# A change to a kernel

A Trainium2 kernel in raw Bass. Each change is traced through the code before it is run; then its result is given, and at the end why.

## The inputs

From the reference program:

~~~python
kernel_name = 'mk_early_fusion_embed_d2_tok_img1024_r4_03e2ab'
~~~

The reference program's inputs, by name, type and shape:

~~~text
x: float32 [16, 256, 256, 1]
x_txt: int32 [16, 32]
L0_tok_Wa: float32 [1024, 1]
L0_tok_ba: float32 [1]
L0_tok_Wd1: float32 [3072, 3]
L0_tok_bd1: float32 [3]
L0_tok_Wd2: float32 [12288, 3]
L0_tok_bd2: float32 [3]
L0_tok_Wd3: float32 [49152, 3]
L0_tok_bd3: float32 [3]
L0_txt_weight: float32 [50257, 256]
L0_txt_lora_A: float32 [50257, 8]
L0_txt_lora_B: float32 [8, 256]
L0_attn_Wq: float32 [256, 1024]
L0_attn_bq: float32 [1024]
L0_attn_Wk: float32 [256, 1024]
L0_attn_bk: float32 [1024]
L0_attn_Wv: float32 [256, 1024]
L0_attn_bv: float32 [1024]
L0_attn_Wo: float32 [1024, 256]
L0_attn_bo: float32 [256]
L0_ffn_g1: float32 [256]
L0_ffn_Wq: float32 [256, 256]
L0_ffn_Wdkv: float32 [256, 128]
L0_ffn_Wuk: float32 [128, 256]
L0_ffn_Wuv: float32 [128, 256]
L0_ffn_Wo: float32 [256, 256]
L0_ffn_g2: float32 [256]
L0_ffn_gate_w: float32 [256, 8]
L0_ffn_w1: float32 [8, 256, 512]
L0_ffn_w2: float32 [8, 512, 256]
L1_attn_U: float32 [256, 32]
L1_ffn_gate_w: float32 [256, 16]
L1_ffn_gate_b: float32 [16]
L1_ffn_ew1: float32 [16, 256, 512]
L1_ffn_ew3: float32 [16, 256, 512]
L1_ffn_ew2: float32 [16, 512, 256]
L1_ffn_sw1: float32 [2, 256, 512]
L1_ffn_sw3: float32 [2, 256, 512]
L1_ffn_sw2: float32 [2, 512, 256]
~~~

## The kernel

This version passes the check below. Parts that the changes do not touch are left out, as marked.

~~~python
from contextlib import ExitStack
import concourse.bass as bass
import numpy as np
from concourse import mybir
ALU = mybir.AluOpType
ACT = mybir.ActivationFunctionType
AX = mybir.AxisListType
F32 = mybir.dt.float32
F32R = mybir.dt.float32r
BF16 = mybir.dt.bfloat16
I32 = mybir.dt.int32
B, IMG, TXT, D = 16, 256, 32, 256
# ... lines 13 to 19 left out
BANK = 512
# ... lines 21 to 37 left out
    def link(self, ins):
        ins.then_inc(self.sem, 1)
        self.n += 1
        self.eng.wait_ge(self.sem, self.n)
# ... lines 42 to 46 left out
    def link(self, ins):
        ins.then_inc(self.tally.sem, 1)
        self.n += 1
        assert self.n <= self.tally.per
        self.eng.wait_ge(self.tally.sem, self.tally.now(self.b, self.n))
# ... lines 52 to 69 left out
def stage_front(nc, A, keep, sem, sb, pb):
# ... lines 71 to 93 left out
    tok_id = sb("tok_id", [128, 4], I32)
# ... lines 95 to 113 left out
    with nc.Block() as block:
        @block.sync
        def _(sp):
            for t in range(NI):
                sp.dma_start(xt[:, t], x_rows[t * 128:(t + 1) * 128]).then_inc(img_in[t], 16)
            for lv, name in enumerate(("L0_tok_Wd3", "L0_tok_Wd2", "L0_tok_Wd1")):
# ... lines 120 to 146 left out
        def _(pool):
# ... lines 148 to 153 left out
            pool.affine_select(out=same_image[:, :, :], in_=same_image[:, :, :], compare_op=ALU.is_ge, fill=0.0, base=0,
                               pattern=[[-32, 4], [0, 32]], channel_multiplier=1).then_inc(same_done, 1)
            pool.wait_ge(same_done, 2)
            pool.affine_select(out=same_image[:, :, :], in_=same_image[:, :, :], compare_op=ALU.is_ge, fill=0.0, base=31,
# ... lines 158 to 181 left out
        def _(dve):
# ... lines 183 to 219 left out
            ch.link(dve.tensor_tensor(z[:, :, :], p_sum[:, 0:NI * 10].rearrange("p (t n) -> p t n", n=10),
                                      bias[:, :].unsqueeze(1).to_broadcast([128, NI, 10]), ALU.add))
            bands = z[:, :, 0:9].rearrange("p t (l k) -> p t l k", k=3)
            ch.link(dve.tensor_reduce(zm[:, :, :], bands, AX.X, ALU.max))
            for t in range(NI):
                last = dve.tensor_tensor(z[:, t, 0:9].rearrange("p (l k) -> p l k", k=3),
                                         z[:, t, 0:9].rearrange("p (l k) -> p l k", k=3),
                                         zm[:, t].unsqueeze(2).to_broadcast([128, 3, 3]), ALU.subtract)
            ch.link(last)
# ... lines 229 to 234 left out
            for t in range(NI):
                for lv in range(3):
                    last = dve.tensor_scalar(wt[:, t, 3 * lv:3 * lv + 3], z[:, t, 3 * lv:3 * lv + 3],
                                             zs[:, t, lv:lv + 1], 0.25 ** (lv + 1), ALU.mult, ALU.mult)
            ch.link(last)
            ch.link(dve.tensor_scalar(wt[:, :, 9], zs[:, :, 3], 1 / 64, None, ALU.mult))
            ch.link(dve.tensor_scalar(nwt[:, :, :], wt[:, :, :], -1.0, None, ALU.mult))
            def synthesise(src, lv, t, dst, cols):
# ... lines 243 to 250 left out
                for u, s in ((0, wt), (1, nwt)):
                    dve.scalar_tensor_tensor(out=lo[:, :, u], in0=h_, scalar=w(s, 0), in1=v3(src), op0=ALU.mult, op1=ALU.add)
                    last = dve.scalar_tensor_tensor(out=hi[:, :, u], in0=d_, scalar=w(s, 2), in1=v3(vv[:, 0:n]), op0=ALU.mult, op1=ALU.add)
                ch.link(last)
# ... lines 255 to 272 left out
class Heads:
# ... lines 274 to 296 left out
    def steps(self, b, step):
# ... lines 298 to 329 left out
    def pe_steps(self, pe, b, claim, q, k, v, ident, extra=None, late=None):
# ... lines 331 to 339 left out
        self.steps(b, step)
    def act_exps(self, act, b, hd):
        wait(act, self.turned, b, hd - 1)
        for j in range(NJ):
            wait(act, self.max_done, b, NJ * hd + j + 1)
            act.activation(self.prob[:, hd % 2, j], self.scores(hd, j), ACT.Exp, bias=self.neg_max[:, hd % 2, j:j + 1],
                           accum_out=self.row_sum[:, hd % 2, j:j + 1]).then_inc(self.exp_done.sem, 1)
# ... lines 347 to 351 left out
    def act_steps(self, act, b, extra=None):
# ... lines 353 to 359 left out
        self.steps(b, step)
# ... lines 361 to 371 left out
    def pool_steps(self, pool, b, late=None):
# ... lines 373 to 376 left out
        self.steps(b, step)
# ... lines 378 to 397 left out
    def dve_steps(self, dve, b, out, extra=None, late=None):
# ... lines 399 to 409 left out
        self.steps(b, step)
class CausalHeads:
# ... lines 412 to 434 left out
    def steps(self, b, step):
# ... lines 436 to 471 left out
    def pe_steps(self, pe, b, claim, q, k, v, ident, mask, extra=None, late=None):
# ... lines 473 to 481 left out
        self.steps(b, step)
# ... lines 483 to 498 left out
    def act_steps(self, act, b, extra=None, late=None):
# ... lines 500 to 508 left out
        self.steps(b, step)
# ... lines 510 to 514 left out
    def dve_divide(self, dve, b, g, bank, to):
# ... lines 516 to 521 left out
        dve.tensor_tensor(to, z[:, :, :, 0:w], inv.to_broadcast([TR, NJ, 4, w]), ALU.mult).then_inc(self.z_done.sem, 1)
    def dve_first(self, dve):
        self.dve_max(dve, -1, self.nh)
    def dve_steps(self, dve, b, extra=None, late=None):
# ... lines 526 to 531 left out
        self.steps(b, step)
# ... lines 533 to 542 left out
def join(*steps):
    def all_of_them(eng, b):
        for step in steps:
# ... lines 546 to 587 left out
def stage_attention(nc, A, keep, sem, sb, pb):
    h, ident = keep["h"], keep["ident"]
    NH, HD = 16, 64
# ... lines 591 to 610 left out
    LEAD = 2
    steps = range(LEAD, NH + LEAD)
    k_at = {hd: (hd + 4) // 2 for hd in steps if hd % 2 == 0}
    q_at = {hd: (hd + 3) // 2 for hd in steps if hd % 2}
    v_at = {hd: (hd + 1) // 4 for hd in steps if hd % 4 == 3}
    X_AT = NH - 5
    out_at = {hd: (hd - 5) // 4 for hd in steps if hd % 4 == 1}
    order = []
    for hd in steps:
# ... lines 620 to 650 left out
    halves = (slice(0, 2), slice(2, NJ))
# ... lines 652 to 667 left out
    with nc.Block() as block:
        @block.sync
        def _(sp):
# ... lines 671 to 690 left out
            for i in range(parts):
                sp.wait_ge(k_low.sem, i * KE * B // parts + 1)
                sp.dma_start(xs[:, some * i:some * i + some], zero[:, :, :].to_broadcast([128, some, D])).then_inc(xs_zeroed, 16)
# ... lines 694 to 723 left out
        def _(act):
            for i, (name, w, k, scale) in enumerate(raws):
# ... lines 726 to 735 left out
            def q_parts(m):
                def parts(act, b):
                    wait(act, q_full, b, m + 1)
                    for i in range(2):
                        r = slice(HD * i, HD * i + HD)
# ... lines 741 to 767 left out
        def _(pe):
            parts = lambda t, *at: tuple(t[(slice(None), p, *at)] for p in range(2))
# ... lines 770 to 778 left out
            def project(n, w, full, m):
                def pair(pe, b):
# ... lines 781 to 784 left out
                    for k in range(KD):
                        mm = matmul3(pe, ring.bank(u)[:, 0:S], parts(w, k, slice(128 * (m % KE), 128 * (m % KE) + 128)), parts(x_t, k),
# ... lines 787 to 791 left out
            def project_v(g):
                def values(pe, b):
                    cols = slice(4 * HD * (g % KV), 4 * HD * (g % KV) + 4 * HD)
                    for i, tiles in enumerate(halves):
                        u = at_use("v", g, i)
                        ring.claim(pe, b, u)
                        for n, j in enumerate(range(NJ)[tiles]):
                            for k in range(KD):
                                mm = matmul3(pe, ring.bank(u)[0:TR, 4 * HD * n:4 * HD * n + 4 * HD], parts(x_t, k, slice(TR * j, TR * j + TR)),
# ... lines 801 to 824 left out
            def output(g):
                def part_of_result(pe, b):
                    wait(pe, heads.heads_out, b, 2 * g + 2)
                    for i, tiles in enumerate(halves):
                        u = at_use("o", g, i)
                        ring.claim(pe, b, u)
                        for n, j in enumerate(range(NJ)[tiles]):
# ... lines 832 to 857 left out
        def _(dve):
# ... lines 859 to 869 left out
            def q_parts(m):
                def parts(dve, b):
                    wait(dve, q_high, b, m + 1)
                    for i in range(2):
                        r = slice(HD * i, HD * i + HD)
                        other = slice(HD * (1 - i), HD * (1 - i) + HD)
# ... lines 876 to 885 left out
            for i, (name, w, k, scale) in enumerate(raws):
# ... lines 887 to 890 left out
            for parity in range(2):
                for part in range(2):
                    dve.tensor_copy(v[:, parity, part, :, :, 1].rearrange("p j i d -> p (j i) d"),
                                    zero[0:TR, :, 0:HD].to_broadcast([TR, 4 * NJ, HD])).then_inc(v_zeroed, 1)
# ... lines 895 to 905 left out
            def add(g):
                def parts(dve, b):
                    wait(dve, h_done, b, 2 * g)
                    for i, tiles in enumerate(halves):
# ... lines 910 to 930 left out
def stage_latent(nc, A, keep, sem, sb, pb):
    h, rows, ident, arrive = keep["h"], keep["rows"], keep["ident"], keep["arrive"]
    NH, HD, HP = 16, 16, 32
    KE = NH * HP // 128
    NE = 8
# ... lines 936 to 970 left out
    LEAD = 8
# ... lines 972 to 1006 left out
    halves = (slice(0, 2), slice(2, NJ))
# ... lines 1008 to 1035 left out
    with nc.Block() as block:
# ... lines 1037 to 1047 left out
        def _(pool):
            pool.memset(low_of[:, :], -1.0).then_inc(padded, 1)
            pool.wait_ge(padded, 1)
            pool.affine_select(out=low_of[:, :], in_=low_of[:, :], compare_op=ALU.is_ge, fill=0.0, base=-HD,
                               pattern=[[-HP, 4]], channel_multiplier=1).then_inc(padded, 1)
            pool.wait_ge(padded, 2)
            pool.affine_select(out=low_of[:, :], in_=low_of[:, :], compare_op=ALU.is_ge, fill=0.0, base=HP - 1,
# ... lines 1055 to 1059 left out
            pool.affine_select(out=mask[:, :], in_=mask[:, :], compare_op=ALU.is_ge, fill=NEG, base=0,
# ... lines 1061 to 1095 left out
        def _(act):
            act.sem_inc(t_t_done.sem, t_t_done.ahead)
            act.sem_inc(heads.out_done.sem, heads.out_done.ahead)
            def mean_squares(src, to, at, src_done, done):
                for j in range(NJ):
                    act.wait_ge(src_done.sem, at(src_done, j + 1))
                    act.activation(squares[:, j:j + 1], src(j), ACT.Square, scale=D ** -0.5,
                                   accum_out=to[:, j:j + 1]).then_inc(done.sem, 1)
# ... lines 1104 to 1147 left out
        def _(pe):
# ... lines 1149 to 1162 left out
            parts = lambda t, *at: tuple(t[(slice(None), p, *at)] for p in range(2))
# ... lines 1164 to 1170 left out
            def project_q(m):
                def project(pe, b):
                    u = at_use("q", m)
                    claim(pe, b, u)
                    m4 = slice(128 * (m % KE), 128 * (m % KE) + 128)
# ... lines 1176 to 1179 left out
            def project_k(m):
                def project(pe, b):
# ... lines 1182 to 1184 left out
                    m4 = slice(128 * (m % KE), 128 * (m % KE) + 128)
                    matmul3(pe, ring.bank(u)[:, 0:S], parts(wuk, m4), parts(c_t), True, True).then_inc(k_full.sem, 1)
                return project
            def project_v(m):
                def project(pe, b):
                    u = at_use("v", m)
                    claim(pe, b, u)
                    cols = slice(128 * (m % 2), 128 * (m % 2) + 128)
                    for j in range(NJ):
                        mm = matmul3(pe, ring.bank(u)[0:TR, 128 * j:128 * j + 128], parts(c_t, slice(TR * j, TR * j + TR)), parts(wuv, cols),
# ... lines 1195 to 1211 left out
            def result(pe, b):
                wait(pe, o_t_done, b, KD)
                for i, tiles in enumerate(halves):
                    u = at_use("o", i)
                    ring.claim(pe, b, u)
                    for n, j in enumerate(range(NJ)[tiles]):
# ... lines 1218 to 1280 left out
        def _(dve):
# ... lines 1282 to 1299 left out
            for hd in range(0, NH, 4):
                dve.tensor_copy(q_t[:, hd:hd + 4], t_t[:, 0:1].to_broadcast([128, 4, S])).then_inc(weights_padded, 1)
# ... lines 1302 to 1322 left out
            def q_stack(m):
                def stack(dve, b):
# ... lines 1325 to 1329 left out
                    for i in range(4):
                        r = slice(HP * i, HP * i + HP)
# ... lines 1332 to 1404 left out
class Arrivals:
    NE = 8
    def __init__(self, sb):
# ... lines 1408 to 1411 left out
        self.until = sb("arr_until", [TR, NJ + 1, self.NE], F32)
# ... lines 1413 to 1416 left out
        self.slot_now = sb("arr_slot_now", [TR, 2, NJ], I32)
# ... lines 1418 to 1421 left out
    def wide(self, a):
        return a.unsqueeze(2).to_broadcast([TR, NJ, self.NE])
    def each(self, a):
        return a.unsqueeze(1).to_broadcast([TR, NJ, self.NE])
    def pool_consts(self, pool, done, seen):
# ... lines 1427 to 1434 left out
        pool.memset(self.until[:, :, :], 0.0).then_inc(done, 1)
        pool.memset(self.tri[:, :], 1.0).then_inc(seen, 1)
        pool.wait_ge(seen, 1)
        pool.affine_select(out=self.tri[:, :], in_=self.tri[:, :], compare_op=ALU.is_gt, fill=0.0, base=0,
                           pattern=[[1, TR]], channel_multiplier=-1).then_inc(done, 1)
    def dve_pick(self, dve, ch, src, top, to):
        ch.link(dve.tensor_reduce(top, src[:, :, :], AX.X, ALU.max))
        ch.link(dve.tensor_tensor(self.pick[:, :, :], src[:, :, :], self.wide(top), ALU.is_ge))
        ch.link(dve.tensor_tensor(self.pick[:, :, :], self.pick[:, :, :], self.each(self.rank[:, :]), ALU.mult))
        ch.link(dve.tensor_reduce(self.best[:, :], self.pick[:, :, :], AX.X, ALU.max))
        ch.link(dve.tensor_tensor(to[:, :, :], self.pick[:, :, :], self.wide(self.best[:, :]), ALU.is_equal))
# ... lines 1446 to 1448 left out
        ch.link(dve.scalar_tensor_tensor(out=self.work[:, :, :], in0=self.first[:, :, :], scalar=NEG, in1=self.logits[:, :, :],
                                         op0=ALU.mult, op1=ALU.add))
        self.dve_pick(dve, ch, self.work, self.top[:, 1, slot(b)], self.second)
    def pool_mask(self, pool, ch):
        ch.link(pool.tensor_tensor(self.mask[:, :, :], self.first[:, :, :], self.second[:, :, :], ALU.add))
        ch.link(pool.tensor_tensor(self.until[:, 0], self.until[:, NJ], self.zero[:, :], ALU.add))
        for j in range(NJ):
            ch.link(pool.tensor_tensor(self.until[:, j + 1], self.until[:, j], self.mask[:, j], ALU.add))
    def pe_places(self, pe, bank):
        n = NJ * self.NE
        pe.matmul(bank[0:TR, 0:n], self.tri[:, :], self.mask[:, :, :], start=True, stop=False)
        return pe.matmul(bank[0:TR, 0:n], self.ones[0:TR, 0:TR], self.until[:, 0:NJ], start=False, stop=True)
# ... lines 1461 to 1463 left out
    def pool_slots(self, pool, ch, b):
        for i, chosen in enumerate((self.first, self.second)):
# ... lines 1466 to 1478 left out
class Experts:
    def __init__(self, nc, sem, sb, pb, name, tile_rows, turns, per_set, gated, fixed=False, n_raw=2, n_x=2):
# ... lines 1481 to 1489 left out
        self.w = [sb(f"{name}_w{p}", [128, sets, 2, *shape], F32R) for p, shape in enumerate(shapes)]
# ... lines 1491 to 1534 left out
    def prepared(self, b, i):
        if self.fixed:
            return ()
        last = isinstance(b, int) and b == self.turns - 1
# ... lines 1539 to 1542 left out
        return [(s, p) for s, p in parts if not (last and s >= 2)]
# ... lines 1544 to 1561 left out
        before = len(self.pieces) * s + p - len(self.raw)
# ... lines 1563 to 1588 left out
    def pe_up(self, pe, b, i, c):
# ... lines 1590 to 1597 left out
        cols = slice(128 * c, 128 * c + 128)
# ... lines 1599 to 1631 left out
    def pe_down(self, pe, b, i, j):
# ... lines 1633 to 1638 left out
        at = slice(self.r * j, self.r * (j + 1))
# ... lines 1640 to 1770 left out
def pool_scatter(pool, slots, rows, dram, limit, done, done_slots):
    if done_slots:
        pool.wait_ge(done_slots[0], done_slots[1])
    for t in range(NT):
        for i in range(2):
            pool.indirect_dma_start(dram, bass.IndirectOffsetOnAxis(ap=slots[:, i, t:t + 1], axis=0), rows[:, t], None,
                                    bounds_check=limit, oob_is_err=False).then_inc(done, 16)
    pool.wait_ge(done, 16 * 2 * NT)
class Combine:
# ... lines 1780 to 1784 left out
    def pool_gather(self, pool, batch, ys, count):
        u = count % self.bufs
        if count >= self.bufs:
            pool.wait_ge(self.added.sem, 2 * NJ * (count - self.bufs + 1))
# ... lines 1789 to 1803 left out
def stage_experts0(nc, A, keep, sem, sb, pb):
    rows, ident, arrive = keep["rows"], keep["ident"], keep["arrive"]
    NE, R = 8, 128
    N = 3 * R
    NC = 2 * NTOK // N + NE
# ... lines 1809 to 1811 left out
    w_row = sb("w_row", [128, NC + 2], I32)
    w_row_now = sb("w_row_now", [128, 2, 2], I32)
    x_row = sb("x_row", [1, NC + 2], I32)
# ... lines 1815 to 1818 left out
    with ExitStack() as inner:
        sb1 = lambda name, shape, dt: inner.enter_context(nc.sbuf_tensor(name, shape, dt))
# ... lines 1821 to 1828 left out
        passed = sb1("passed", [128, NC + 2, NE], F32)
        taken = sb1("taken", [128, NC + 2, NE], F32)
        shift = sb1("shift", [128, NE], F32)
# ... lines 1832 to 1837 left out
        with nc.Block() as block:
# ... lines 1839 to 1860 left out
            def _(pe):
                pe.wait_ge(chosen, 1)
                arrive.pe_places(pe, p_place)
                pe.matmul(p_total[:, 0:NE], arrive.ones[0:TR, :], arrive.until[:, NJ], start=True, stop=True).then_inc(counted, 1)
            @block.vector
            def _(dve):
# ... lines 1867 to 1876 left out
                ch.link(dve.tensor_tensor(filled[:, :, :], p_total[:, 0:NE].unsqueeze(2).to_broadcast([128, NE, MOST]),
                                          bound[:, :].unsqueeze(1).to_broadcast([128, NE, MOST]), ALU.is_gt))
# ... lines 1879 to 1881 left out
                ch.link(dve.tensor_tensor(passed[:, :, :], chunk_id[:, :].unsqueeze(2).to_broadcast(wide),
                                          chunks_until[:, :].unsqueeze(1).to_broadcast(wide), ALU.is_ge))
                dve.tensor_tensor(taken[:, :, :], passed[:, :, :], n_chunks[:, :].unsqueeze(1).to_broadcast(wide), ALU.mult)
                ch.link(dve.tensor_reduce(of_chunk[:, :], passed[:, :, :], AX.X, ALU.add))
                ch.link(dve.tensor_reduce(first_of[:, :], taken[:, :, :], AX.X, ALU.add))
                ch.link(dve.tensor_tensor(first_of[:, :], chunk_id[:, :], first_of[:, :], ALU.subtract))
                ch.link(dve.scalar_tensor_tensor(out=first_of[:, :], in0=of_chunk[:, :], scalar=float(MOST), in1=first_of[:, :],
                                                 op0=ALU.mult, op1=ALU.add))
                ch.link(dve.tensor_scalar(x_row[:, :], first_of[0:1, :], float(N), None, ALU.mult))
                ch.link(dve.tensor_scalar(of_chunk[:, :], of_chunk[:, :], float(NE - 1), 128.0, ALU.min, ALU.mult))
                ch.link(dve.tensor_scalar(w_row[:, :], of_chunk[:, :], part_id[:, 0:1], None, ALU.add))
                ch.link(dve.tensor_tensor(shift[:, :], chunks_until[:, :], n_chunks[:, :], ALU.subtract))
                ch.link(dve.scalar_tensor_tensor(out=shift[0:TR, :], in0=shift[0:TR, :], scalar=float(N), in1=arrive.region[:, :],
                                                 op0=ALU.mult, op1=ALU.subtract))
                dve.tensor_copy(step[0:TR, 0:1], shift[0:TR, 0:1])
                ch.link(dve.tensor_tensor(step[0:TR, 1:NE], shift[0:TR, 1:NE], shift[0:TR, 0:NE - 1], ALU.subtract))
                dve.wait_ge(slots_done, 1)
                for e in range(NE):
                    last = dve.tensor_scalar(part[:, e], arrive.rows_of_all[:, :, :], float(e * REGION0), step[0:TR, e:e + 1], ALU.is_ge, ALU.mult)
                ch.link(last)
# ... lines 1902 to 1907 left out
    with ExitStack() as inner:
        sb2 = lambda name, shape, dt: inner.enter_context(nc.sbuf_tensor(name, shape, dt))
        pb2 = lambda name, shape, dt: inner.enter_context(nc.psum_tensor(name, shape, dt))
        ex = Experts(nc, sem, sb2, pb2, "ex0", R, NC // 2, 1, False, n_raw=4)
# ... lines 1912 to 1958 left out
def stage_distance(nc, A, keep, sem, sb, pb):
    h, rows, ident, logits = keep["h"], keep["rows"], keep["ident"], keep["logits1"]
    R, NE = 32, 16
# ... lines 1962 to 1994 left out
    with nc.Block() as block:
# ... lines 1996 to 2026 left out
        def _(act):
# ... lines 2028 to 2038 left out
            def exps(at):
                for j in range(NJ):
                    act.wait_ge(max_done.sem, at(max_done, j + 1))
                    act.activation(prob[:, j], p_s[j][:, 0:S], ACT.Exp, bias=neg_max[:, j:j + 1],
                                   accum_out=row_sum[:, j:j + 1]).then_inc(exp_done.sem, 1)
# ... lines 2044 to 2050 left out
            def apply_and_route(b, last=False):
                if not last:
# ... lines 2053 to 2064 left out
            apply_and_route(B - 1, last=True)
        @block.tensor
        def _(pe):
# ... lines 2068 to 2102 left out
            def apply_and_route(b, last=False):
# ... lines 2104 to 2108 left out
                if not last:
                    turn(xn, xn_done, turned_x, lambda tally, n: tally.before(b, n))
                weigh(b, 1)
                if not last:
# ... lines 2113 to 2115 left out
                if not last:
# ... lines 2117 to 2127 left out
            apply_and_route(B - 1, last=True)
        @block.vector
        def _(dve):
# ... lines 2131 to 2150 left out
            def apply_and_route(b, last=False):
# ... lines 2152 to 2154 left out
                for j in range(NJ):
                    if j == NJ - 1 and not last:
# ... lines 2157 to 2161 left out
                if not last:
                    maxima(at_turn(b))
                dve.wait_ge(h_done.sem, h_done.now(b, NJ))
                dve.sem_inc(norm_c.stats_seen, 1)
                norm_c.dve_stats(dve, lambda j: h[:, slot(b, j)], at_now(b))
                if not last:
                    dve.wait_ge(turned_x.sem, turned_x.now(b, 1))
                    dve.wait_ge(kept_x.sem, kept_x.before(b, 1))
                    apply_x(b + 2, at_now(b))
                dve.wait_ge(turned_c.sem, turned_c.before(b, 1))
                dve.wait_ge(kept_c.sem, kept_c.before(b, 1))
                norm_c.dve_apply(dve, lambda j: h[:, slot(b, j)], lambda j: xc[:, j:j + 1], at_now(b), xc_done)
            with dve.Fori(0, B - 1) as b:
                apply_and_route(b)
            apply_and_route(B - 1, last=True)
CAP = 720
LOWEST = -3.4028234663852886e38
def shared_expert(nc, A, keep, sem, e, pool_work, slots=None, weight=None):
    h, rows, ident = keep["h"], keep["rows"], keep["ident"]
    with ExitStack() as inner:
        sb = lambda name, shape, dt: inner.enter_context(nc.sbuf_tensor(name, shape, dt))
        pb = lambda name, shape, dt: inner.enter_context(nc.psum_tensor(name, shape, dt))
        ex = Experts(nc, sem, sb, pb, f"sh{e}", TR, B // 2, 1, True, fixed=True, n_raw=3)
        cb = Combine(sem, sb, "cb1", slots, weight, 0, bufs=2) if slots is not None else None
        out_stored = sem(f"out_stored{e}")
        out = keep["out"].rearrange("b (j p) d -> p (b j) d", p=TR)
        with nc.Block() as block:
            @block.sync
            def _(sp):
                for p, name in enumerate(("sw1", "sw3", "sw2")):
                    sp.dma_start(ex.raw_of(0, p), A["L1_ffn_" + name][e].rearrange("p k n -> p (k n)")).then_inc(ex.raw_in[p][0].sem, 16)
                def store(b, i):
                    if cb:
                        sp.wait_ge(cb.added.sem, b * (4 * NJ) + 2 * NJ * (i + 1))
                        sp.dma_start(out[:, slot(b * 2 + i)], h[:, slot(b * 2 + i)]).then_inc(out_stored, 16)
                ex.sp_program(sp, lambda b, i: rows[:, slot(b * 2 + i)], store)
                if cb:
                    sp.wait_ge(out_stored, 16 * B)
            @block.gpsimd
            def _(pool):
                if cb:
                    for b in range(B):
                        cb.pool_gather(pool, b, keep["ys"][0:SLOTS1], b)
                else:
                    pool_work(pool)
            @block.scalar
            def _(act):
                ex.act_program(act)
            @block.tensor
            def _(pe):
                ex.pe_program(pe, ident)
            @block.vector
            def _(dve):
                def result(b, i, j):
                    ex.dve_add(dve, b, i, j, h[:, slot(b * 2 + i, j)], 0.5)
                tile = lambda b, i: lambda j: h[:, slot(b * 2 + i, j)]
                share = lambda b, i: lambda c, j: weight[:, c, slot(b * 2 + i, j)]
                def first_routed(b, i):
                    dve.wait_ge(cb.here[i].sem, cb.here[i].now(b, 16 * 2 * NJ))
                    dve.wait_ge(ex.y_done.sem, ex.y_done.now(b, 3 * i + 3))
                    cb.dve_half(dve, 0, tile(b, i), share(b, i), i)
                def second_routed(b, i):
                    dve.wait_ge(cb.added.sem, b * (4 * NJ) + 2 * NJ * i + NJ)
                    cb.dve_half(dve, 1, tile(b, i), share(b, i), i)
                ex.dve_program(dve, result, (first_routed, second_routed) if cb else None)
def stage_experts1(nc, A, keep, sem, sb, pb):
    rows, ident, logits = keep["rows"], keep["ident"], keep["logits1"]
    xs, ys = keep["xs"], keep["ys"]
    NE, R = 16, 120
    N = 3 * R
    assert NE * CAP == SLOTS1 and CAP % N == 0
    G, P = 6, 128
    W = G * TR
    assert P // NE * G == NT
    shape = [TR, NT, NE]
    slots = sb("slots1", [TR, 2, NT], I32)
    weight = sb("weight1", [TR, 2, NT], F32)
    gather_slot = sb("gather_slot", [TR, 2, NT], I32)
    rdve, rseen, b_in, scattered = (sem(n) for n in ("rt1_dve", "rt1_seen", "rt1_in", "scattered1"))
    rank_done, bits_done, same_done, lower_done, base_done = (sem(n) for n in ("rank_done", "bits_done", "same_done1", "lower_done", "base_done"))
# ... lines 2242 to 2248 stand in the diff
        gate_b = sb2("gate_b", [TR, NE], F32)
        rank = sb2("rank1", [TR, NE], F32)
        score = sb2("score", shape, F32)
        token_max = sb2("token_max", [TR, NT], F32)
        top = sb2("top1", [TR, 2, NT], F32)
        best = sb2("best1", [TR, NT], F32)
        work, pick, first, second, mask = (sb2(n + "1", shape, F32) for n in ("work", "pick", "first", "second", "mask"))
        own = sb2("own", [TR, G, P // NE, NE], F32)
        values = sb2("values1", [TR, 2, NT, NE], F32)
        slot_f = sb2("slot_f1", [TR, 2, NT], F32)
        chosen_here = sb2("chosen_here", [TR, 2, NT], F32)
        own_t = sb2("own_t", [P, W], F32)
        over, equal, until, taken = (sb2(n, [P, W], F32) for n in ("over", "equal", "until1", "placing"))
        ones = sb2("ones1", [P, W], F32)
        expert = sb2("expert1", [P, NE], F32)
        expert_slot = sb2("expert_slot", [P, NE], F32)
        slot_base = sb2("slot_base", [P, 1], F32)
        same = sb2("same", [P, P], F32)
# ... lines 2267 to 2275 stand in the diff
        real = sb2("real", [P, 1], F32)
        room = sb2("room", [P, 1], F32)
        base = sb2("base1", [P, 1], F32)
        p_own = [pb2(f"p_own{u}", [P, BANK], F32) for u in range(2)]
        p_back = [pb2(f"p_back{u}", [P, BANK], F32) for u in range(2)]
        p_count = [pb2(f"p_count{u}", [P, BANK], F32) for u in range(2)]
        p_tally = pb2("p_tally", [P, BANK], F32)
        turned_in = lambda a: p_own[a // 4][:, TR * (a % 4):TR * (a % 4) + TR]
        turned_back = lambda a: p_back[a // 4][0:TR, P * (a % 4):P * (a % 4) + P]
        of_group = lambda a: a.rearrange("p (r a) e -> p a r e", a=G)
        with nc.Block() as block:
            @block.sync
            def _(sp):
                sp.dma_start(gate_b[:, :], A["L1_ffn_gate_b"].partition_broadcast(TR)).then_inc(b_in, 16)
            @block.gpsimd
            def _(pool):
                pool.iota(rank[:, :], pattern=[[-1, NE]], base=NE, channel_multiplier=0,
                          allow_small_or_imprecise_dtypes=True).then_inc(rank_done, 1)
# ... lines 2294 to 2301 stand in the diff
                pool.wait_ge(chosen, 1)
                ch = Chain(pool, rseen)
                for i, one in enumerate((first, second)):
                    ch.link(pool.tensor_tensor(values[:, i], logits[:, 0:NT], one[:, :, :], ALU.mult))
                    n = NE
                    while n > 1:
                        n //= 2
                        ch.link(pool.tensor_tensor(values[:, i, :, 0:n], values[:, i, :, 0:n], values[:, i, :, n:2 * n], ALU.add))
                pool.sem_inc(values_done, 1)
            @block.scalar
            def _(act):
                act.wait_ge(shifted, 1)
                act.activation(score[:, :, :], score[:, :, :], ACT.Exp).then_inc(exp_done, 1)
            @block.tensor
            def _(pe):
                pe.wait_ge(own_done, 1)
                for a in range(G):
# ... lines 2319 to 2331 stand in the diff
                for a in range(G):
                    mm = pe.transpose(turned_back(a), taken[:, TR * a:TR * a + TR], ident[:, :])
                mm.then_inc(place_turned, 1)
            @block.vector
            def _(dve):
                ch = Chain(dve, rdve)
                wide = lambda a: a.unsqueeze(2).to_broadcast(shape)
                each = lambda a: a.unsqueeze(1).to_broadcast(shape)
                lg = logits[:, 0:NT]
                ch.link(dve.tensor_reduce(token_max[:, :], lg, AX.X, ALU.max))
                ch.link(dve.tensor_tensor(score[:, :, :], lg, wide(token_max[:, :]), ALU.subtract))
                dve.sem_inc(shifted, 1)
                dve.tensor_reduce(expert[:, :], ident[:, :].rearrange("p (r e) -> p e r", e=NE), AX.X, ALU.add).then_inc(same_done, 1)
                dve.wait_ge(same_done, 1)
                dve.tensor_copy(same[:, :].rearrange("p (r e) -> p r e", e=NE), expert[:, :].unsqueeze(1).to_broadcast([P, P // NE, NE]))\
                   .then_inc(same_done, 1)
                dve.wait_ge(base_done, 2)
                ch.link(dve.tensor_tensor(expert_slot[:, :], expert_slot[:, :], expert[:, :], ALU.mult))
                ch.link(dve.tensor_reduce(slot_base[:, :], expert_slot[:, :], AX.X, ALU.add))
                dve.wait_ge(bits_done, steps)
                ch.link(dve.tensor_copy(bits[:, :], bits_f[:, :]))
                dve.wait_ge(exp_done, 1)
                ch.link(dve.tensor_reduce(token_max[:, :], score[:, :, :], AX.X, ALU.add))
                ch.link(dve.reciprocal(token_max[:, :], token_max[:, :]))
                ch.link(dve.tensor_tensor(score[:, :, :], score[:, :, :], wide(token_max[:, :]), ALU.mult))
                dve.wait_ge(b_in, 16)
                ch.link(dve.tensor_tensor(score[:, :, :], score[:, :, :], each(gate_b[:, :]), ALU.add))
                dve.wait_ge(rank_done, 1)
                for i, (from_, to) in enumerate(((score, first), (work, second))):
                    if i:
                        ch.link(dve.scalar_tensor_tensor(out=work[:, :, :], in0=first[:, :, :], scalar=NEG, in1=score[:, :, :],
                                                         op0=ALU.mult, op1=ALU.add))
                    ch.link(dve.tensor_reduce(top[:, i], from_[:, :, :], AX.X, ALU.max))
                    ch.link(dve.tensor_tensor(pick[:, :, :], from_[:, :, :], wide(top[:, i]), ALU.is_ge))
                    ch.link(dve.tensor_tensor(pick[:, :, :], pick[:, :, :], each(rank[:, :]), ALU.mult))
                    ch.link(dve.tensor_reduce(best[:, :], pick[:, :, :], AX.X, ALU.max))
                    ch.link(dve.tensor_tensor(to[:, :, :], pick[:, :, :], wide(best[:, :]), ALU.is_equal))
                dve.sem_inc(chosen, 1)
                ch.link(dve.tensor_tensor(mask[:, :, :], first[:, :, :], second[:, :, :], ALU.add))
                ch.link(dve.tensor_scalar(score[:, :, :], mask[:, :, :], 1.0, -LOWEST, ALU.subtract, ALU.mult))
                ch.link(dve.tensor_tensor(work[:, :, :], lg, mask[:, :, :], ALU.mult))
                dve.tensor_tensor(own[:, :, :, :], of_group(score[:, :, :]), of_group(work[:, :, :]), ALU.add).then_inc(own_done, 1)
                dve.wait_ge(own_turned, 1)
                dve.tensor_copy(own_t[:, 0:4 * TR], p_own[0][:, 0:4 * TR])
                ch.link(dve.tensor_copy(own_t[:, 4 * TR:W], p_own[1][:, 0:2 * TR]))
# ... lines 2377 to 2401 stand in the diff
                dve.wait_ge(offset, 1)
                ch.link(dve.tensor_copy(base[:, :], p_tally[:, 1:2]))
                ch.link(dve.scalar_tensor_tensor(out=room[:, :], in0=p_tally[:, 0:1], scalar=-1.0, in1=base[:, :],
                                                 op0=ALU.mult, op1=ALU.subtract))
                ch.link(dve.scalar_tensor_tensor(out=room[:, :], in0=room[:, :], scalar=float(CAP), in1=real[:, :],
                                                 op0=ALU.add, op1=ALU.mult))
                ch.link(dve.scalar_tensor_tensor(out=equal[:, :], in0=until[:, :], scalar=room[:, :], in1=equal[:, :],
                                                 op0=ALU.is_le, op1=ALU.mult))
                ch.link(dve.tensor_tensor(over[:, :], over[:, :], equal[:, :], ALU.add))
                ch.link(dve.tensor_tensor_scan(until[:, :], ones[:, :], over[:, :], 0.0, ALU.mult, ALU.add))
                dve.sem_inc(tallied, 1)
                dve.wait_ge(offset, 2)
                ch.link(dve.tensor_tensor(base[:, :], p_tally[:, 2:3], slot_base[:, :], ALU.add))
                dve.scalar_tensor_tensor(out=taken[:, :], in0=until[:, :], scalar=base[:, :], in1=over[:, :],
                                         op0=ALU.add, op1=ALU.mult).then_inc(placed, 1)
                dve.wait_ge(place_turned, 1)
                for i, one in enumerate((first, second)):
                    for u, n in ((0, 4), (1, 2)):
                        last = dve.tensor_tensor(of_group(pick[:, :, :])[:, 4 * u:4 * u + n],
                                                 p_back[u][0:TR, 0:P * n].rearrange("p (a r e) -> p a r e", a=n, e=NE),
                                                 of_group(one[:, :, :])[:, 4 * u:4 * u + n], ALU.mult)
                    ch.link(last)
                    ch.link(dve.tensor_reduce(slot_f[:, i], pick[:, :, :], AX.X, ALU.add))
                dve.tensor_scalar(slots[:, :, :], slot_f[:, :, :], float(SLOTS1), None, ALU.add)
                dve.tensor_scalar(gather_slot[:, :, :], slot_f[:, :, :], float(SLOTS1), float(SLOTS1 - 1), ALU.add, ALU.min)
                ch.link(dve.tensor_scalar(chosen_here[:, :, :], slot_f[:, :, :], 0.0, None, ALU.is_lt))
                dve.wait_ge(values_done, 1)
                ch.link(dve.tensor_tensor(weight[:, :, :], chosen_here[:, :, :], values[:, :, :, 0], ALU.mult))
    shared_expert(nc, A, keep, sem, 0, lambda pool: pool_scatter(pool, slots, rows, xs, SLOTS1 - 1, scattered, None))
    with ExitStack() as inner:
        sb2 = lambda name, shape, dt: inner.enter_context(nc.sbuf_tensor(name, shape, dt))
        pb2 = lambda name, shape, dt: inner.enter_context(nc.psum_tensor(name, shape, dt))
        ex = Experts(nc, sem, sb2, pb2, "ex1", R, NE // 2, CAP // N, True, n_x=1)
        with nc.Block() as block:
            @block.sync
            def _(sp):
                ex.sp_program(sp, lambda b, i: chunk_rows(xs, b, 4, i, R),
                              lambda b, i: ex.y_store(sp, b, i, chunk_rows(ys, b, 4, i, R)))
                for u in range(2):
                    sp.wait_ge(ex.y_out[u].sem, ex.y_out[u].now(ex.turns, 0))
            @block.gpsimd
            def _(pool):
                with pool.Fori(0, ex.turns) as b:
                    for s in range(2):
                        for p, name in enumerate(("ew1", "ew3", "ew2")):
                            ex.raw_free(pool, b, s, p)
                            pool.sem_inc(rseen, 1)
                            pool.dma_start(ex.raw_of(s, p).unsqueeze(1),
                                           A["L1_ffn_" + name][bass.ds(b * 2 + s, 1)].rearrange("e p k n -> p e (k n)"))\
                                .then_inc(ex.raw_in[p][s % 2].sem, 16)
                for p in ex.pieces:
                    for t in ex.raw_in[p]:
                        pool.wait_ge(t.sem, t.now(ex.turns, 0))
            @block.scalar
            def _(act):
                ex.act_program(act)
            @block.tensor
            def _(pe):
                ex.pe_program(pe, ident)
            @block.vector
            def _(dve):
                ex.dve_program(dve, lambda b, i, j: ex.dve_out(dve, b, i, j))
    shared_expert(nc, A, keep, sem, 1, None, gather_slot, weight)
STAGES = (stage_front, stage_attention, stage_latent, stage_experts0, stage_distance, stage_experts1)
def build(nc, A, out):
    with ExitStack() as whole:
        def sem(name):
            return whole.enter_context(nc.semaphore(name))
        def big(name):
            return whole.enter_context(nc.sbuf_tensor(name, [TR, NT + NJ, D], F32))
        keep = {
            "ident": whole.enter_context(nc.sbuf_tensor("ident", [128, 128], F32)),
            "arrive": Arrivals(lambda name, shape, dt: whole.enter_context(nc.sbuf_tensor(name, shape, dt))),
            "slots0": whole.enter_context(nc.sbuf_tensor("slots0", [TR, 2, NT], I32)),
            "weight0": whole.enter_context(nc.sbuf_tensor("weight0", [TR, 2, NT + NJ], F32)),
            "ident_done": sem("ident_done"),
            "h0": nc.dram_tensor("h0", [NTOK, D], F32).ap(),
            "xs": nc.dram_tensor("xs", [SLOTS0, D], F32).ap(),
            "ys": nc.dram_tensor("ys", [32 * 384, D], F32).ap(),
            "out": out,
# ... lines 2482 to 2526 left out
~~~

## The check

Each version is built for the chip and then run in the instruction-level simulator with its race detector on. The run must end, and the outputs must be finite and agree with the reference within bounds. A version can fail by a data race, a semaphore race, a deadlock, NaN or inf, wrong values, a read of memory that it has not written, or a refusal by the build. The simulator fills memory that was never written with NaN and refuses most reads of bytes that still belong to an earlier tile.

## Change 1, to the kernel above

~~~diff
--- before.py
+++ after.py
@@ -2242,7 +2242,8 @@
     shifted, exp_done, chosen, own_done, own_turned = (sem(n) for n in ("shifted", "exp1_done", "chosen1", "own_done", "own_turned"))
     summed, totalled, tallied, offset, placed, place_turned = (sem(n) for n in ("summed", "totalled", "tallied", "offset", "placed1", "place_turned"))
     values_done = sem("values_done")
-    steps = 31
+    top_bit, rounds = 30, range(28, -1, -2)
+    steps = 1 + 3 * len(rounds)
     with ExitStack() as inner:
         sb2 = lambda name, shape, dt: inner.enter_context(nc.sbuf_tensor(name, shape, dt))
         pb2 = lambda name, shape, dt: inner.enter_context(nc.psum_tensor(name, shape, dt))
@@ -2267,9 +2268,10 @@
         lower = sb2("lower", [P, P], F32)
         bits_f = sb2("bits_f", [P, steps], F32)
         bits = sb2("bits", [P, steps], I32)
-        count = sb2("count", [P, 2], F32)
-        trial = sb2("trial", [P, 2], I32)
-        passed = sb2("passed1", [P, 1], I32)
+        count = sb2("count", [P, 2, 3], F32)
+        trial = sb2("trial", [P, 3], I32)
+        reached = sb2("reached", [P, 3], F32)
+        passed = sb2("passed1", [P, 1], F32)
         raised = sb2("raised", [P, 1], I32)
         started = sb2("started", [P, 1], F32)
         limit = sb2("limit", [P, 1], I32)
@@ -2294,8 +2296,11 @@
                 pool.iota(expert_slot[:, :], pattern=[[CAP, NE]], base=-SLOTS1 - 1, channel_multiplier=0,
                           allow_small_or_imprecise_dtypes=True).then_inc(base_done, 1)
                 pool.memset(ones[:, :], 1.0).then_inc(base_done, 1)
-                for n in range(steps):
-                    pool.memset(bits_f[:, n:n + 1], float(2 ** (steps - 1 - n))).then_inc(bits_done, 1)
+                pool.memset(bits_f[:, 0:1], float(2 ** top_bit)).then_inc(bits_done, 1)
+                for i, shift in enumerate(rounds):
+                    for k in range(3):
+                        n = 1 + 3 * i + k
+                        pool.memset(bits_f[:, n:n + 1], float((k + 1) * 2 ** shift)).then_inc(bits_done, 1)
                 pool.wait_ge(same_done, 2)
                 pool.affine_select(out=lower[:, :], in_=same[:, :], compare_op=ALU.is_gt, fill=0.0, base=0,
                                    pattern=[[1, P]], channel_multiplier=-1).then_inc(lower_done, 1)
@@ -2319,13 +2324,14 @@
                     mm = pe.transpose(turned_in(a), own[:, a], ident[0:TR, 0:TR])
                 mm.then_inc(own_turned, 1)
                 pe.wait_ge(same_done, 2)
-                for n in range(steps + 1):
+                for n in range(len(rounds) + 2):
                     pe.wait_ge(summed, n + 1)
-                    pe.matmul(p_count[n % 2][:, 0:1], same[:, :], count[:, n % 2:n % 2 + 1], start=True, stop=True).then_inc(totalled, 1)
+                    w = 3 if n > 1 else 1
+                    pe.matmul(p_count[n % 2][:, 0:w], same[:, :], count[:, n % 2, 0:w], start=True, stop=True).then_inc(totalled, 1)
                 pe.wait_ge(lower_done, 1)
                 pe.wait_ge(tallied, 1)
-                pe.matmul(p_tally[:, 0:1], same[:, :], count[:, 0:1], start=True, stop=True)
-                pe.matmul(p_tally[:, 1:2], lower[:, :], count[:, 1:2], start=True, stop=True).then_inc(offset, 1)
+                pe.matmul(p_tally[:, 0:1], same[:, :], count[:, 0, 0:1], start=True, stop=True)
+                pe.matmul(p_tally[:, 1:2], lower[:, :], count[:, 1, 0:1], start=True, stop=True).then_inc(offset, 1)
                 pe.wait_ge(tallied, 2)
                 pe.matmul(p_tally[:, 2:3], lower[:, :], until[:, W - 1:W], start=True, stop=True).then_inc(offset, 1)
                 pe.wait_ge(placed, 1)
@@ -2377,25 +2383,30 @@
                 def compare(to, threshold, op, total):
                     return dve.tensor_scalar(to[:, :], own_t[:, :], threshold, 0.0, op, ALU.add, accum_out=total)
                 ch.link(dve.memset(started[:, :], 0.0))
-                compare(over, started[:, :], ALU.is_ge, count[:, 0:1]).then_inc(summed, 1)
+                compare(over, started[:, :], ALU.is_ge, count[:, 0, 0:1]).then_inc(summed, 1)
                 dve.wait_ge(totalled, 1)
                 ch.link(dve.tensor_scalar(started[:, :], p_count[0][:, 0:1], float(CAP), 1.0, ALU.is_ge, ALU.subtract))
                 ch.link(dve.tensor_copy(limit[:, :], started[:, :]))
                 ch.link(dve.tensor_tensor(trial[:, 0:1], limit[:, :], bits[:, 0:1], ALU.bitwise_xor))
-                for n in range(steps):
-                    now, then = trial[:, n % 2:n % 2 + 1], trial[:, (n + 1) % 2:(n + 1) % 2 + 1]
-                    u = (n + 1) % 2
-                    compare(over, now.bitcast(F32), ALU.is_ge, count[:, u:u + 1]).then_inc(summed, 1)
-                    ch.link(dve.tensor_tensor(passed[:, :], now, bits[:, n:n + 1], ALU.bitwise_xor))
-                    if n + 1 < steps:
-                        ch.link(dve.tensor_tensor(passed[:, :], passed[:, :], bits[:, n + 1:n + 2], ALU.bitwise_xor))
-                    dve.wait_ge(totalled, n + 2)
-                    ch.link(dve.scalar_tensor_tensor(out=raised[:, :], in0=p_count[u][:, 0:1], scalar=float(CAP), in1=bits_f[:, n:n + 1],
-                                                     op0=ALU.is_ge, op1=ALU.mult))
-                    ch.link(dve.tensor_tensor(then if n + 1 < steps else limit[:, :], passed[:, :], raised[:, :], ALU.bitwise_xor))
+                compare(over, trial[:, 0:1].bitcast(F32), ALU.is_ge, count[:, 1, 0:1]).then_inc(summed, 1)
+                dve.wait_ge(totalled, 2)
+                ch.link(dve.scalar_tensor_tensor(out=raised[:, :], in0=p_count[1][:, 0:1], scalar=float(CAP), in1=bits_f[:, 0:1],
+                                                 op0=ALU.is_ge, op1=ALU.mult))
+                ch.link(dve.tensor_tensor(limit[:, :], limit[:, :], raised[:, :], ALU.bitwise_xor))
+                for i, shift in enumerate(rounds):
+                    u = i % 2
+                    three = slice(1 + 3 * i, 4 + 3 * i)
+                    ch.link(dve.tensor_tensor(trial[:, :], limit[:, :].to_broadcast([P, 3]), bits[:, three], ALU.bitwise_xor))
+                    for k in range(3):
+                        last = compare((over, equal, until)[k], trial[:, k:k + 1].bitcast(F32), ALU.is_ge, count[:, u, k:k + 1])
+                    last.then_inc(summed, 1)
+                    dve.wait_ge(totalled, i + 3)
+                    ch.link(dve.tensor_scalar(reached[:, :], p_count[u][:, 0:3], float(CAP), 0.0, ALU.is_ge, ALU.add, accum_out=passed[:, :]))
+                    ch.link(dve.tensor_scalar(raised[:, :], passed[:, :], float(2 ** shift), None, ALU.mult))
+                    ch.link(dve.tensor_tensor(limit[:, :], limit[:, :], raised[:, :], ALU.bitwise_xor))
                 threshold = limit[:, :].bitcast(F32)
-                compare(equal, threshold, ALU.is_equal, count[:, 1:2])
-                ch.link(compare(over, threshold, ALU.is_gt, count[:, 0:1]))
+                compare(equal, threshold, ALU.is_equal, count[:, 1, 0:1])
+                ch.link(compare(over, threshold, ALU.is_gt, count[:, 0, 0:1]))
                 dve.sem_inc(tallied, 1)
                 dve.tensor_scalar(real[:, :], threshold, LOWEST, None, ALU.is_gt)
                 ch.link(dve.tensor_tensor_scan(until[:, :], ones[:, :], equal[:, :], 0.0, ALU.mult, ALU.add))
~~~

### Trace

1. Hunks in order.
- Setup: `steps` goes from 31 to `1 + 3 * len(rounds)`. `range(28, -1, -2)` has 15 entries, so `steps` is 46.
- Tiles: `count` [P,2,3], `trial` [P,3], new `reached` [P,3]; `passed` becomes F32. `bits_f` and `bits` have 46 columns.
- Pool: 1 + 45 memsets into `bits_f`, semaphore `bits_done`.
- PE: 17 matmuls into `p_count[n % 2]`, width 1 or 3; two `p_tally` matmuls reindexed.
- DVE: the bit-by-bit search becomes one top-bit step and 15 two-bit rounds. Compares write `over`, `equal`, `until`; semaphores `summed`, `totalled`.

2. Do the `bits_f` columns and `bits_done` agree? Column 0 is 2^30. For i=0, n=1,2,3 get 1, 2 and 3 times 2^28. For i=7, shift 14, n=22..24. For i=14, n=43..45 get 1, 2, 3. All 46 columns are written once, giving 46 increments against `dve.wait_ge(bits_done, steps)`. Each value has at most two significant bits, so fp32 and the copy to I32 are exact, and 3*2^28 = 805306368 fits. This closes.

3. Semaphore counts. `summed` gets 1 (start), 1 (top bit) and 15 (rounds), 17 in all. PE loops n = 0..16 and waits n+1, last 17. `totalled` reaches 17; DVE waits 1, 2, then `i + 3` = 3..17. `tallied` and `offset` are unchanged. No wait is short or unreachable.

4. Slots and banks. Round i uses `u = i % 2`; PE serves it as n = i+2, so `n % 2` is the same. n=0 uses slot 0, n=1 slot 1, n=2 slot 0 again. Could round 0 overwrite `count[:, 0]` while PE reads it for n=0? DVE passed `dve.wait_ge(totalled, 1)` before. Round 14 uses slot 0, and the later equality compare writes `count[:, 1, 0:1]`, last read at n=15, covered by waits for 16 and 17.
In PSUM, n=4 rewrites the bank read by DVE in round 0. PE waits for `summed` 5, given in round 2, after the link on the `reached` read. That orders the bank in both directions.

5. Only the third compare in a round increments `summed`. Are the first two accumulator columns complete? The Trainium skill says VectorE's queue is strict FIFO, and an engine-attached increment fires on completion of its instruction. The three compares write disjoint full tiles and disjoint columns. PE's wait covers all three columns by that order. The next rewrite of `over` follows `totalled` and further links. `trial` is linked before it serves as a scalar. `passed` is linked before `raised` reads it, and `raised` before the XOR. `equal` and `until` have no earlier contents needed; both are rewritten before their final use.

6. Operand legality. `limit[:, :].to_broadcast([P, 3])` and `bits[:, three]` are both I32 and 3 wide. `p_count[u][:, 0:3]` is the only PSUM input of its instruction. Matmul moving width 3 fits in a bank. `reached` and `passed` are F32. `raised` is passed times 2^shift, at most 3*2^28, exact into I32. Tile growth is a few dozen words per partition. Nothing is refused on these grounds.

7. Is counting the passed trials equal to choosing the highest passed trial? That needs the three outcomes to be monotone: trial 1 passes if trial 2 does, trial 2 if trial 3 does.
Positive start: `limit` = 0. Trials grow as floats, and infinity or NaN patterns lie only at the top, failing last. Monotone.
Negative start: `started` = 0 - 1 = -1, so `limit` = 0xFFFFFFFF. XOR with growing bits shrinks the magnitude, so finite thresholds rise. But the pattern starts among negative NaNs, which come before the finite ones. This needs the numbers.

8. Which data reach that region? `score = (mask - 1) * -LOWEST`, so every token not routed to an expert has LOWEST = -FLT_MAX = 0xFF7FFFFF in `own`. There are 16 * 288 = 4608 tokens, each with two choices: 9216 choices over 16 experts, average 576. CAP is 720 and 16 * 720 = 11520 > 9216. At least one expert must therefore hold fewer than 720 real tokens, whatever the inputs. For such an expert the right threshold is LOWEST, and `real` becomes 0.

9. Run that expert. Count of values >= 0 is below 720, so `limit` = 0xFFFFFFFF. Top bit: trial 0xBFFFFFFF, about -2; count below 720, not raised.
- Shift 28: trials 0xEFFFFFFF, 0xDFFFFFFF, 0xCFFFFFFF, all finite and above LOWEST; fewer than 720 each, `passed` 0.
- Shift 26: 0xFBFFFFFF, 0xF7FFFFFF, 0xF3FFFFFF; `passed` 0.
- Shift 24: 0xFEFFFFFF, 0xFDFFFFFF, 0xFCFFFFFF; `passed` 0.
- Shift 22: bits 0x00400000, 0x00800000, 0x00C00000. Trials are 0xFFBFFFFF, 0xFF7FFFFF, 0xFF3FFFFF. The first has exponent all ones and a nonzero mantissa: a NaN. By IEEE comparison x >= NaN is false, count 0. The second is LOWEST exactly: count 4608, passes. The third lies above LOWEST: only real tokens, below 720, fails.

10. So `passed` = 1, `raised` = 1 * 2^22, and `limit` = 0xFFFFFFFF xor 0x00400000 = 0xFFBFFFFF. The passing trial was number 2, needing 2 * 2^22. Monotonicity is broken here. The old loop tried bit 23 alone before bit 22, gave 0xFF7FFFFF, and never used a NaN trial on this path.

11. Can later rounds recover? Shift 20 tries 0xFFAFFFFF, 0xFF9FFFFF, 0xFF8FFFFF, all NaN since bits 30..23 stay set. Lower rounds touch only lower bits: `passed` 0 each time. The last round leaves `limit` = 0xFFBFFFFF.

12. Effect. `compare(equal, threshold, ALU.is_equal, ...)` and `compare(over, threshold, ALU.is_gt, ...)` give zeros. `real` is 0, so `room` is 0, and `equal` stays 0 through `op1=ALU.mult`. `over` is 0 everywhere, so `taken` is 0 for every token of that expert. `slot_f` is 0, `slots` becomes SLOTS1, out of bounds and dropped, and `chosen_here` (`is_lt` 0) is 0, so `weight` is 0. The expert's whole contribution vanishes from its real tokens.

13. Does a NaN come out instead? The NaN sits in an integer tile read as a scalar threshold. Compare results and accumulators are 0 or finite counts, and every downstream quantity in step 12 is finite. A simulator that objects to a NaN scalar read would stop here instead; the printed code does not decide that, and the Trainium skill does not say how VectorE compares with NaN.

14. Weighing: semaphores, banks and operands close. The search fails on every schedule for each expert with under CAP tokens, of which at least one must exist. Their routed outputs are dropped while values stay finite. Forecast: wrong values; NaN detection on the way is the lesser possibility.

Verdict before the run: it gives wrong values (chance of passing: 4 in 100).

### Result

The version produced NaN or inf.

~~~text
NonfiniteError: trial has 104 nan elements, 81.25%
~~~

## Trying a fix

Step 9 found the fault: the shift 22 trial 0xFFBFFFFF; step 13 allowed a stop at its read. The 104 elements, 81.25% of a 128-row `trial` column, are 13 experts' eight rows. Pairing bits 24 and 23, with bit 0 left single, avoids that pattern.

~~~diff
--- before.py
+++ after.py
@@ -2243,5 +2243,5 @@
     summed, totalled, tallied, offset, placed, place_turned = (sem(n) for n in ("summed", "totalled", "tallied", "offset", "placed1", "place_turned"))
     values_done = sem("values_done")
-    top_bit, rounds = 30, range(28, -1, -2)
+    low_bit, rounds = 0, range(29, -1, -2)
     steps = 1 + 3 * len(rounds)
     with ExitStack() as inner:
@@ -2297,5 +2297,5 @@
                           allow_small_or_imprecise_dtypes=True).then_inc(base_done, 1)
                 pool.memset(ones[:, :], 1.0).then_inc(base_done, 1)
-                pool.memset(bits_f[:, 0:1], float(2 ** top_bit)).then_inc(bits_done, 1)
+                pool.memset(bits_f[:, 0:1], float(2 ** low_bit)).then_inc(bits_done, 1)
                 for i, shift in enumerate(rounds):
                     for k in range(3):
@@ -2327,5 +2327,5 @@
                 for n in range(len(rounds) + 2):
                     pe.wait_ge(summed, n + 1)
-                    w = 3 if n > 1 else 1
+                    w = 3 if 0 < n <= len(rounds) else 1
                     pe.matmul(p_count[n % 2][:, 0:w], same[:, :], count[:, n % 2, 0:w], start=True, stop=True).then_inc(totalled, 1)
                 pe.wait_ge(lower_done, 1)
@@ -2388,12 +2388,6 @@
                 ch.link(dve.tensor_scalar(started[:, :], p_count[0][:, 0:1], float(CAP), 1.0, ALU.is_ge, ALU.subtract))
                 ch.link(dve.tensor_copy(limit[:, :], started[:, :]))
-                ch.link(dve.tensor_tensor(trial[:, 0:1], limit[:, :], bits[:, 0:1], ALU.bitwise_xor))
-                compare(over, trial[:, 0:1].bitcast(F32), ALU.is_ge, count[:, 1, 0:1]).then_inc(summed, 1)
-                dve.wait_ge(totalled, 2)
-                ch.link(dve.scalar_tensor_tensor(out=raised[:, :], in0=p_count[1][:, 0:1], scalar=float(CAP), in1=bits_f[:, 0:1],
-                                                 op0=ALU.is_ge, op1=ALU.mult))
-                ch.link(dve.tensor_tensor(limit[:, :], limit[:, :], raised[:, :], ALU.bitwise_xor))
                 for i, shift in enumerate(rounds):
-                    u = i % 2
+                    u = (i + 1) % 2
                     three = slice(1 + 3 * i, 4 + 3 * i)
                     ch.link(dve.tensor_tensor(trial[:, :], limit[:, :].to_broadcast([P, 3]), bits[:, three], ALU.bitwise_xor))
@@ -2401,8 +2395,15 @@
                         last = compare((over, equal, until)[k], trial[:, k:k + 1].bitcast(F32), ALU.is_ge, count[:, u, k:k + 1])
                     last.then_inc(summed, 1)
-                    dve.wait_ge(totalled, i + 3)
+                    dve.wait_ge(totalled, i + 2)
                     ch.link(dve.tensor_scalar(reached[:, :], p_count[u][:, 0:3], float(CAP), 0.0, ALU.is_ge, ALU.add, accum_out=passed[:, :]))
                     ch.link(dve.tensor_scalar(raised[:, :], passed[:, :], float(2 ** shift), None, ALU.mult))
                     ch.link(dve.tensor_tensor(limit[:, :], limit[:, :], raised[:, :], ALU.bitwise_xor))
+                u = (len(rounds) + 1) % 2
+                ch.link(dve.tensor_tensor(trial[:, 0:1], limit[:, :], bits[:, 0:1], ALU.bitwise_xor))
+                compare(over, trial[:, 0:1].bitcast(F32), ALU.is_ge, count[:, u, 0:1]).then_inc(summed, 1)
+                dve.wait_ge(totalled, len(rounds) + 2)
+                ch.link(dve.scalar_tensor_tensor(out=raised[:, :], in0=p_count[u][:, 0:1], scalar=float(CAP), in1=bits_f[:, 0:1],
+                                                 op0=ALU.is_ge, op1=ALU.mult))
+                ch.link(dve.tensor_tensor(limit[:, :], limit[:, :], raised[:, :], ALU.bitwise_xor))
                 threshold = limit[:, :].bitcast(F32)
                 compare(equal, threshold, ALU.is_equal, count[:, 1, 0:1])
~~~

For an underfull expert the shift 23 trials are 0xFF7FFFFF, 0xFEFFFFFF and 0xFE7FFFFF; only the first passes, giving LOWEST, and later trials stay finite. `summed` and `totalled` still reach 17, `steps` stays 46, and tile sizes do not change. Slots match `n % 2`. The largest bit value, 3 * 2^29, is exact in fp32 and fits I32. The remaining risk is a fault in code after the search, which the stop at `trial` hid. Chance of passing: 88 in 100.

The patched version passed the check.

The run shows that no NaN threshold is read for these inputs and that the outputs agree with the reference within bounds; the patched version was not run on a chip. The patch cures the fault, since bits 24 and 23 are now tried in one round and bit 0 alone. It gives up nothing of the change: 15 two-bit rounds, 46 columns and 17 sums remain. The slot and wait edits were not tested apart from the regrouping.

## Why change 1 failed

In the fp32 format a pattern with exponent all ones and a nonzero mantissa is a NaN, and the run shows that the simulator refuses it as a threshold. The old loop tried bit 23 alone, before bit 22. That gave LOWEST, which every token reaches, so bit 23 was flipped before any candidate flipped mantissa bits only.

Harm on a chip is conditional: if `is_ge` against NaN is false, `limit` ends wrong; if it is true, `passed` is 2 and 2 * 2^22 reaches LOWEST correctly.

The trace in hindsight. Steps 8 to 10 found the real cause. Step 13 named a stop at the NaN read as possible, but followed the finite results after the compare, and step 14 ranked wrong values above it. `trial[:, k:k + 1].bitcast(F32)` hands the compare an fp32 operand that is NaN, and it is read at shift 22, before any wrong value can reach an output.

Steps 9 to 12 also rest on a false result from `is_ge` against NaN, which step 9 took from IEEE. Step 14 then said that the search fails "on every schedule". With a true result the round gives `passed` 2 and `limit` 0xFF7FFFFF, so the wrong value was conditional, while the NaN operand was not.

To carry over. When a bitwise search over float patterns is regrouped into several bits per round, list every candidate pattern, including those that sequential pruning used to skip. A NaN candidate read as fp32 is itself the first failure in this check, whatever the comparison returns.
